# A change to a kernel

A Trainium2 kernel in raw Bass. Each change is traced through the code before it is run; then its result is given, and at the end why.

## The inputs

From the reference program:

~~~python
kernel_name = 'mk_xattn_ffn_d4_seqx_r8_4d8c52'
~~~

The reference program's inputs, by name, type and shape:

~~~text
x: float32 [2, 256, 128]
ctx_1024: float32 [2, 512, 128]
fside_BxS2_0: float32 [2, 512]
L0_xattn_w_out: float32 [128, 128]
L0_xattn_b_out: float32 [128]
L0_ffn_Wg: float32 [128, 8]
L0_ffn_alpha: float32 [8]
L0_ffn_ln_w: float32 [8, 128]
L0_ffn_ln_b: float32 [8, 128]
L0_ffn_fc1_w: float32 [8, 128, 512]
L0_ffn_fc1_b: float32 [8, 512]
L0_ffn_fc2_w: float32 [8, 512, 128]
L0_ffn_fc2_b: float32 [8, 128]
L1_xattn_Wq: float32 [128, 128]
L1_xattn_bq: float32 [128]
L1_xattn_Wk: float32 [128, 128]
L1_xattn_bk: float32 [128]
L1_xattn_Wv: float32 [128, 128]
L1_xattn_bv: float32 [128]
L1_xattn_Wo: float32 [128, 128]
L1_xattn_bo: float32 [128]
L1_ffn_index_b: int32 [256]
L1_ffn_index_t: int32 [256]
L1_ffn_sw1: float32 [64, 128]
L1_ffn_sb1: float32 [64]
L1_ffn_sw2: float32 [64, 128]
L1_ffn_sb2: float32 [64]
L1_ffn_sw3: float32 [128, 64]
L1_ffn_sb3: float32 [128]
L1_ffn_s_ln_g: float32 [64]
L1_ffn_s_ln_b: float32 [64]
L1_ffn_sg_w: float32 [1, 128]
L1_ffn_sg_b: float32 [1]
L1_ffn_eg_w: float32 [8, 128]
L1_ffn_eg_b: float32 [8]
L1_ffn_exp_bias: float32 [8]
L1_ffn_ew1: float32 [8, 64, 128]
L1_ffn_eb1: float32 [8, 64]
L1_ffn_ew2: float32 [8, 64, 128]
L1_ffn_eb2: float32 [8, 64]
L1_ffn_ew3: float32 [8, 128, 64]
L1_ffn_eb3: float32 [8, 128]
L1_ffn_sel_ln_g: float32 [64]
L1_ffn_sel_ln_b: float32 [64]
L2_xattn_Wq: float32 [128, 128]
L2_xattn_Wk: float32 [128, 128]
L2_xattn_Wv: float32 [128, 128]
L2_ffn_clip_x: float32 [1]
L2_ffn_clip_down: float32 [1]
L2_ffn_w_gate: float32 [352, 128]
L2_ffn_w_up: float32 [352, 128]
L2_ffn_w_down: float32 [128, 352]
L3_xattn_Wq: float32 [128, 16, 64]
L3_xattn_bq: float32 [16, 64]
L3_xattn_Wk: float32 [128, 16, 64]
L3_xattn_bk: float32 [16, 64]
L3_xattn_Wv: float32 [128, 16, 64]
L3_xattn_bv: float32 [16, 64]
L3_xattn_Wo: float32 [16, 64, 128]
L3_xattn_bo: float32 [128]
L3_ffn_ln1_w: float32 [128]
L3_ffn_ln2_w: float32 [128]
L3_ffn_wqkv: float32 [192, 128]
L3_ffn_wo: float32 [128, 128]
L3_ffn_gate_w: float32 [8, 128]
L3_ffn_w13: float32 [8, 512, 128]
L3_ffn_w2: float32 [8, 128, 256]
~~~

## The kernel

This version passes the check below. Parts that the changes do not touch are left out, as marked.

~~~python
from contextlib import ExitStack
import numpy as np
import concourse.bass as bass
from concourse import mybir
F32 = mybir.dt.float32
BF16 = mybir.dt.bfloat16
I32 = mybir.dt.int32
U32 = mybir.dt.uint32
ALU = mybir.AluOpType
ACT = mybir.ActivationFunctionType
AX_X = mybir.AxisListType.X
ABSMAX = bass.bass_isa.ReduceOp.absmax
P = 128
NT = 4
T = NT * P
B = 2
SQ = T // B
SK = 512
NK = B * SK
KT = NK // P
H = 16
HD = 8
NPART = 3
PAD = 96
MROW = PAD + 4 * NPART
# ... lines 26 to 33 left out
DH3 = 64
# ... lines 35 to 41 left out
COLS = dict(ln0_w=E, ln0_b=E, fc1_b=E * 4, gcol=5, bq3=8, bk3=8, rms1=1, rms2=1, maskk=KT,
            bsel=5 * NU, fc2_b=P, b9=P)
ROWS = dict(bo0=P, alpha=E, bq1=P, bk1=P, bv1=P, bo1=P, gb=NU, ebias=E, bo3=P,
            clip=2, bv3=1024)
# ... lines 46 to 50 left out
def columns(widths):
    at, out = 0, {}
    for name, width in widths.items():
        out[name] = (at, at + width)
        at += width
    return out, at
def mega_kernel(nc, d, out_dram):
    ctx = ExitStack()
    with ctx:
        def sb(name, shape, dt=F32):
            return ctx.enter_context(nc.sbuf_tensor(name, shape, dt))
        def sem(name):
            return ctx.enter_context(nc.semaphore(name))
        def pack(name, widths):
            at, width = columns(widths)
            t = sb(name, [P, width])
            return t, {k: t[:, a:b] for k, (a, b) in at.items()}
        const_t, C = pack("const_t", CONST)
        cols_t, CB = pack("cols_t", COLS)
        rows_t, RB = pack("rows_t", ROWS)
# ... lines 71 to 75 left out
        REP = sb("REP", [P, 4 * H * PAD], BF16)
        REPv = REP[:, :].rearrange("p (t h r) -> p t h r", t=4, h=H)
        VX = sb("VX", [P, 8192])
        Vaug = VX[:, 0:4096].rearrange("p (k h w) -> p k h w", k=KT, h=H)
# ... lines 80 to 83 left out
        V3 = Kst[:, :, :].rearrange("p h k -> p (h k)").bitcast(F32).rearrange("p (k n) -> p k n", k=KT)
# ... lines 85 to 90 left out
        W3 = REP[:, :].bitcast(F32).rearrange("p (m n) -> p m n", m=3)
# ... lines 92 to 103 left out
        V2 = FC[:, 5632:6656].rearrange("p (k n) -> p k n", k=KT)
# ... lines 105 to 119 left out
        SG = PR[:, 4096:5632].rearrange("p (c t) -> p c t", c=3)
        h2T = PR[:, 5632:7168].rearrange("p (c t) -> p c t", c=3)
        qrope = PR[:, 0:NT * 160].rearrange("p (t n) -> p t n", t=NT)
        qrot = PR[:, 1024:1024 + NT * 160].rearrange("p (t n) -> p t n", t=NT)
        x = sb("x", [P, NT, P])
        xn = sb("xn", [P, NT, P])
        scr = sb("scr", [P, 4 * T])
        lnT = scr[:, 0:T]
        zT = scr[:, T:2 * T]
        Onat = scr[:, 2 * T:3 * T].rearrange("p (t n) -> p t n", t=NT)
        OT = scr[:, 3 * T:4 * T]
        P3 = Qst[:, :, :].rearrange("p h t -> p (h t)").bitcast(F32).rearrange("p (s k) -> p s k", s=8)
        OT3b = [OT3, scr[:, :].rearrange("p (r q) -> p r q", r=8)]
        parts = sb("parts", [P, NPART, SK + SQ], BF16)
        rest = sb("rest", [P, T])
        ctxT = sb("ctxT", [P, NK])
        CTXN = PR[:, 0:1024].rearrange("p (k n) -> p k n", k=KT)
# ... lines 137 to 142 stand in the diff
        nhalf = sb("nhalf", [P, 64])
        rstd = sb("rstd", [P, 64])
        mxs = sb("mxs", [P, 2, 2, 4])
        mr = sb("mr", [P, 8])
        mp = sb("mp", [P, 2, 2, NPART, 4], BF16)
        rden = sb("rden", [P, 2, 4])
        warmth = sb("warmth", [P, 2])
        nm3 = sb("nm3", [P, 8])
        sum3 = sb("sum3", [P, 16])
        rsum3 = sb("rsum3", [P, 8])
        bq3s = sb("bq3s", [P, 8])
        lg = sb("lg", [P, NT, NU])
        v8 = sb("v8", [P, NT, E])
        i8 = sb("i8", [P, NT, E], U32)
        i8f = sb("i8f", [P, NT, E])
        gt = sb("gt", [P, NT, 8])
        oh = sb("oh", [P, 2, NT, E])
# ... lines 160 to 163 left out
        qs = sb("qs", [P, 48])
        ps = ctx.enter_context(nc.psum_tensor("ps", [P, 8, 512], F32))
        def bank(b, n=1):
            return ps[:, b:b + n, :].rearrange("p b n -> p (b n)")
        def bankb(b):
            return ps[:, b, :].bitcast(BF16)
        names = """ld_const ld_x ld_ctxT ld_ctx ld_cols ld_rows ld_sel ld_wa ld_wb ld_fc1 ld_fc2
            ld_w12 ld_w3s ld_b12 ld_w2 ld_wd ld_w3 ld_idx ld_w13 ld_w2e
            dve_done pool_done setup_dve setup_pool
            parts_ready rep_dve rep_act rep_pool rep_turned stack_dve stack_act
            var_ready rstd_ready xn_ready xn_turned lnT_ready
            smax_ready smax_read m_ready m_turned mrow_ready st_ready p_ready pv_ready ot_ready
            ot_turned o_ready onat_turned onatT_ready proj_ready x_ready
            kv1_ready kv1_read logit_ready comb_ready comb_turned combT_ready hd_ready
            h_ready act_ready y_ready y_added gate_exp gate_diff
            u_ready hh_ready silu_ready c_ready sq_ready var1_ready std1_ready z_ready z_turned zT_dve zT_act
            b9_ready b9_read
# ... lines 181 to 187 stand in the diff
        S = {n: sem(n) for n in names}
        s = type("Sems", (), S)
        block = ctx.enter_context(nc.Block())
        tiles = []
        for b in range(B):
            tiles += [("k", t, H) for t in range(4 * b, 4 * b + 4)] + [("q", t, H) for t in range(2 * b, 2 * b + 2)]
        tiles += [("k", t, H) for t in range(KT)] + [("Q", t, H) for t in range(NT)]
        for t in range(NT):
            tiles += [("4", t, KV3), ("r", t, H)]
        lots = []
        lots_till = []
        for n, (_, _, heads) in enumerate(tiles):
            for h in range(0, heads, 8):
                lots.append((n, h, min(8, heads)))
            lots_till.append(len(lots))
        PARTS_TILL = [n for n in range(4) for _ in range(2 if n % 2 else 4)] + [*range(4, 12)] + [12] * 4 \
            + [13] * 4 + [14] * 4
# ... lines 205 to 219 left out
        def stack_copy(eng, n, tl, h0, nh):
            kind, t, _ = tiles[tl]
            dst = {"k": Kst, "q": Qst, "Q": Qst, "r": Qst, "4": K4}[kind]
            src = bankb(lot_bank(n))[0:PAD, 0:nh * P].rearrange("p (h t) -> p h t", h=nh)
            to = dst[0:PAD, h0:h0 + nh, t * P:(t + 1) * P]
            return eng.tensor_copy(to, src) if eng is nc.vector else eng.copy(to, src)
        def spread(eng, n):
            kind, t, heads = tiles[n]
            j, done = {nc.gpsimd: (0, s.rep_pool), nc.scalar: (1, s.rep_act), nc.vector: (2, s.rep_dve)}[eng]
            at = {"k": P * (t % 4), "q": SK + P * (t % 2), "Q": P * t, "4": 160 * t + P, "r": 160 * t}[kind]
            eng.wait_ge(s.parts_ready, NPART * PARTS_TILL[n] + j + 1)
# ... lines 231 to 234 left out
            src = parts[:, j, at:at + heads * HD].rearrange("p (h o c) -> p h o c", h=heads, o=1)\
                .to_broadcast([P, heads, 3, HD])
            i = eng.copy(to, src) if eng is nc.scalar else eng.tensor_copy(to, src)
# ... lines 238 to 252 left out
        SCALES = [float(P) ** -0.5, float(HD) ** -0.5, float(HD) ** -0.5]
# ... lines 254 to 259 left out
        def v3_bank(n):
            return n % 3 if n < 12 else 6 + n % 2
# ... lines 262 to 267 left out
        def add_expert(dve, e, count, b0, y_base=0):
# ... lines 269 to 272 left out
            for t in range(NT):
                i = dve.scalar_tensor_tensor(out=x[:, t, :], in0=y[:, t, :], scalar=comb[:, t, e:e + 1],
                                             in1=x[:, t, :], op0=ALU.mult, op1=ALU.add)
            i.then_inc(s.y_added, 1)
        @block.sync
        def _(sp):
# ... lines 279 to 281 left out
            sp.dma_start(rows_t[:, :], d["rows"]).then_inc(s.ld_rows, 16)
            sp.dma_start(Kst[PAD:MROW, :, :], d["sel"]).then_inc(s.ld_sel, 16)
# ... lines 284 to 299 left out
            sp.dma_start(W3, d["w3"]).then_inc(s.ld_w3, 16)
# ... lines 301 to 307 left out
        def _(pool):
            chain = [0]
            def link(ins):
                chain[0] += 1
                ins.then_inc(s.pool_done, 1)
                pool.wait_ge(s.pool_done, chain[0])
            pool.memset(nhalf[:, :], -0.5).then_inc(s.setup_pool, 1)
            pool.memset(VX[:, 0:4096], 0.0).then_inc(s.setup_pool, 1)
            pool.wait_ge(s.setup_pool, 2)
            pool.memset(Vaug[:, :, :, HD:HD + 1], 1.0).then_inc(s.setup_pool, 1)
            def rstd_of(k):
                pool.wait_ge(s.var_ready, k + 1)
                link(pool.tensor_scalar(ve[:, 0:NT], mv[:, :, 1], EPS, None, ALU.add))
                pool.tensor_tensor(rstd[:, 0:NT], ve[:, 0:NT], nhalf[:, 0:NT], ALU.pow)\
                    .then_inc(s.rstd_ready, 1)
            pool.wait_ge(s.setup_dve, 1)
            spread(pool, 0)
            spread(pool, 1)
            rstd_of(0)
            for n in range(2, 12):
                spread(pool, n)
# ... lines 329 to 334 stand in the diff
                spread(pool, n)
            rstd_of(3)
# ... lines 337 to 353 stand in the diff
                for c in range(3):
# ... lines 355 to 370 stand in the diff
            pool.memset(REP[:, :].bitcast(F32), 0.0).then_inc(s.setup_pool, 1)
            pool.wait_ge(s.setup_pool, 5)
            for n in PHASE_TILES[2]:
                spread(pool, n)
            rstd_of(10)
        @block.scalar
        def _(act):
            def ln_out(k):
                act.wait_ge(s.xn_turned, TURNS.index(k) + 1)
                dst = zT if k == 2 else lnT
                if k in (9, 10):
                    w = CB["rms1"] if k == 9 else CB["rms2"]
                    act.activation(dst[:, :], bank(0), ACT.Copy, scale=w).then_inc(s.lnT_ready, 1)
                else:
                    act.copy(dst[:, :], bank(0)).then_inc(s.lnT_ready, 1)
            def attention(a):
                scale = SCALES[a]
                for step in range(G + 5):
                    g = step - 2
                    n_units = (UNIT[a + 1] - UNIT[a]) // G
                    for part in range(2):
                        if 0 <= g < G:
                            for u in range(part * n_units // 2, (part + 1) * n_units // 2):
# ... lines 394 to 398 left out
                                act.activation(PRg[:, g % 2, u * 1024:u * 1024 + width],
                                               bank(3 + 2 * (n % 2), 2)[:, 0:width], ACT.Exp,
                                               scale=scale).then_inc(s.p_ready, 1)
                        if part == 0 and 0 <= step - 1 < G:
# ... lines 403 to 406 left out
                            act.copy(Qst[PAD:MROW, h0:h0 + 4, b * SQ:(b + 1) * SQ],
                                     bankb(2)[0:12, 0:SQ].unsqueeze(1).to_broadcast([12, 4, SQ]))\
                               .then_inc(s.mrow_ready, 1)
                    if 0 <= step - 3 < G:
# ... lines 411 to 414 left out
                        act.copy(OT[:, (m % 2) * SQ:(m % 2 + 1) * SQ], bank(7)[:, (m % 2) * SQ:(m % 2 + 1) * SQ])\
# ... lines 416 to 418 left out
            def queries3(r):
                act.wait_ge(s.q3_ready, r + 1)
                act.activation(Q3[:, r, :], bank(O_BANKS[r % 2]), ACT.Identity,
                               bias=bq3s[:, r:r + 1], scale=float(DH3) ** -0.5).then_inc(s.q3_out, 1)
            def attention3():
                for n in range(PAIRS3 + LAG):
                    m = n - LAG
                    for half in range(2):
                        if m >= 0:
                            g, c, qt, _, _ = pair3(m)
                            act.wait_ge(s.t3_ready, 2 * m + half + 1)
                            if m % 4 == 0 and half == 0 and g >= 2:
                                act.wait_ge(s.pv3_ready, g - 1)
                            to = PRg[:, g % 2, (2 * c + half) * 1024:(2 * c + half + 1) * 1024]\
                                .rearrange("p (k q) -> p k q", k=4)
                            act.copy(to[:, :, qt * P:(qt + 1) * P],
                                     bank(T_BANKS[half]).rearrange("p (k q) -> p k q", k=4))\
                                .then_inc(s.pt3_ready, 1)
                        if n < PAIRS3:
                            i = 2 * n + half
                            act.wait_ge(s.nm3_ready, i + 1)
                            if n >= 4:
                                act.wait_ge(s.t3_ready, 2 * (n - 4) + half + 1)
                            act.activation(P3[:, i % 8, :], bank(S_BANKS[n % 2][half]), ACT.Exp,
# ... lines 443 to 446 left out
            def onat_out(n):
                act.wait_ge(s.onat_turned, n + 1)
                act.copy(OT[:, :], bank(0)).then_inc(s.onatT_ready, 1)
# ... lines 450 to 461 left out
            for e in range(E):
                for c in range(4):
# ... lines 464 to 467 left out
                    act.activation(actT[:, e % 2, c, :], bank(c), ACT.Gelu_apprx_tanh,
                                   bias=CB["fc1_b"][:, n:n + 1]).then_inc(s.act_ready, 1)
# ... lines 470 to 472 left out
                    spread_and_stack(act, [], [K1[e - 2]])
            spread_and_stack(act, [K1[E - 1]], K1[E - 2:E])
            ln_out(3)
            spread_and_stack(act, PHASE_TILES[1][8:12], PHASE_TILES[1][8:12])
            warm(ACT.Exp)
            attention(1)
            onat_out(1)
            ln_out(4)
            act.wait_ge(s.logit_ready, 2)
            act.wait_ge(s.gate_diff, 2)
            act.activation(comb[:, :, :], lg[:, :, :], ACT.Exp, scale=-1.0).then_inc(s.gate_exp, 1)
            act.wait_ge(s.gate_diff, 3)
            act.activation(gt[:, :, 1], gt[:, :, 0], ACT.Exp).then_inc(s.gate_exp, 1)
            for t in range(NT):
                act.wait_ge(s.hh_ready, t + 1)
                act.activation(SL[:, t, :, :], HH[:, t, :, 0:H1], ACT.Silu).then_inc(s.silu_ready, 1)
            def values3(n0, n1):
# ... lines 490 to 496 stand in the diff
                act.activation(SL[:, 2 * half:2 * half + 2, :, :], U[:, 2 * half:2 * half + 2, 0:NU, :],
                               ACT.Square).then_inc(s.sq_ready, 1)
            warm(ACT.Sqrt)
            values3(6, 9)
            act.wait_ge(s.var1_ready, 1)
            act.activation(rstd[:, 0:NT * NU], ve[:, 0:NT * NU], ACT.Sqrt).then_inc(s.std1_ready, 1)
            values3(9, 12)
            for n in range(4):
                act.wait_ge(s.kv2_ready, n + 1)
                to = KT2[:, n * 512:(n + 1) * 512] if n < 2 else \
                    V2[:, 4 * n - 8:4 * n - 4, :].rearrange("p k n -> p (k n)")
                act.copy(to, bank(6 + n % 2)).then_inc(s.kv2_read, 1)
            for r in range(1, 5, 2):
                act.wait_ge(s.z_turned, r + 1)
                act.activation(ZT[:, r, :], bank(r), ACT.Copy, scale=CB["gcol"][:, r:r + 1])\
                    .then_inc(s.zT_act, 1)
            def keys3(n0, n1):
                for n in range(n0, n1):
                    act.wait_ge(s.k3_ready, n + 1)
                    act.activation(K3[:, n // 2, (n % 2) * 512:(n % 2 + 1) * 512], bank(k3_bank(n)),
                                   ACT.Identity, bias=CB["bk3"][:, n // 2:n // 2 + 1]).then_inc(s.k3_act, 1)
            keys3(0, 4)
            ln_out(5)
            act.wait_ge(s.ld_rows, 16)
            act.activation(qs[:, 8:10], RB["clip"], ACT.Exp, scale=-1.0).then_inc(s.clip_exp, 1)
            for t in range(NT):
                act.wait_ge(s.nm2_ready, t + 1)
                act.activation(P2[:, t, :], bank(t), ACT.Exp, bias=qs[:, 16 + t:17 + t],
                               accum_out=qs[:, 20 + t:21 + t]).then_inc(s.p2_ready, 1)
            for t in range(NT):
                act.wait_ge(s.p2_turned, t + 1)
                act.copy(PT2[:, t, :, :].rearrange("p k q -> p (k q)"), bank(4 + t))\
# ... lines 529 to 531 left out
            for n in range(3):
                act.wait_ge(s.wq_turned, n + 1)
                if n < 2:
                    i = act.copy(wgT[:, n, :, :].rearrange("p c n -> p (c n)"), bankb(1 + n)[:, 0:3 * P])
                else:
                    act.copy(wdT[:, 0:2, :].rearrange("p c n -> p (c n)"), bankb(3)[:, 0:2 * P])
                    i = act.copy(wdT[0:I2R, 2, :], bankb(3)[0:I2R, 2 * P:3 * P])
# ... lines 539 to 541 left out
            act.copy(xqT[:, :], bankb(0)[:, 0:T]).then_inc(s.xqT_ready, 1)
            act.wait_ge(s.scales_ready, 1)
            for c in range(3):
                n = P if c < 2 else I2R
                act.wait_ge(s.g2_ready, 2 * c + 1)
                act.activation(SG[0:n, c, :], bank(c)[0:n, :], ACT.Silu, scale=qs[0:n, 28 + c:29 + c])\
# ... lines 548 to 551 left out
            act.wait_ge(s.bq3_ready, 1)
# ... lines 553 to 572 left out
        def _(dve):
            chain = [0]
            def link(ins):
                chain[0] += 1
                ins.then_inc(s.dve_done, 1)
                dve.wait_ge(s.dve_done, chain[0])
            told = {}
            def signal(ins, name):
                told[name] = told.get(name, 0) + 1
                ins.then_inc(S[name], 1)
                dve.wait_ge(S[name], told[name])
            def normalise(k, to=xn, keep=None):
# ... lines 585 to 596 left out
                for t in range(NT):
                    i = dve.tensor_scalar(to[:, t, :], src[:, t, :], mv[:, t, 0:1], rstd[:, t:t + 1],
                                          ALU.subtract, ALU.mult)
                i.then_inc(s.xn_ready, 1)
            def rms_normalise(k):
                for t in range(NT):
                    i = dve.tensor_tensor_reduce(out=rest[:, t * P:(t + 1) * P], in0=x[:, t, :],
                                                 in1=x[:, t, :], scale=1.0 / P, scalar=0.0, op0=ALU.mult,
                                                 op1=ALU.add, accum_out=mv[:, t, 1:2])
# ... lines 606 to 611 left out
            def split(src, at, n):
# ... lines 613 to 616 left out
                r = rest[:, 0:n]
                signal(dve.tensor_copy(parts[:, 0, at:at + n], src), 'parts_ready')
                link(dve.tensor_tensor(r, src, parts[:, 0, at:at + n], ALU.subtract))
                signal(dve.tensor_copy(parts[:, 1, at:at + n], r), 'parts_ready')
                link(dve.tensor_tensor(r, r, parts[:, 1, at:at + n], ALU.subtract))
                signal(dve.tensor_copy(parts[:, 2, at:at + n], r), 'parts_ready')
            def max_bank(a, g, u):
# ... lines 624 to 634 left out
                i.then_inc(s.smax_read, 1)
# ... lines 636 to 639 left out
            def attention(a):
                n_banks = (MAXB[a + 1] - MAXB[a]) // G
                for step in range(G + 4):
                    for part in range(8):
                        if step < G:
                            for u in range(part * n_banks // 8, (part + 1) * n_banks // 8):
                                max_bank(a, step, u)
                        g = step - 4
                        if 0 <= g < G:
# ... lines 649 to 652 left out
                            if part == 2:
                                dve.wait_ge(s.ot_turned, groups(a, g) + 1)
                                mark = marked(dve.reciprocal(rden[:, :, :].unsqueeze(3), o[:, :, :, HD:HD + 1]))
                            elif part == 3:
# ... lines 657 to 660 left out
                    if step < G:
# ... lines 662 to 664 left out
                        dve.wait_ge(s.smax_read, MAXB[a] + (step + 1) * n_banks)
# ... lines 666 to 668 left out
                        link(dve.scalar_tensor_tensor(out=r, in0=m, scalar=-1.0, in1=to[:, :, 0, :],
                                                      op0=ALU.mult, op1=ALU.subtract))
                        link(dve.tensor_copy(to[:, :, 1, :], r))
                        dve.tensor_tensor(to[:, :, 2, :], r, to[:, :, 1, :], ALU.subtract)\
                            .then_inc(s.m_ready, 1)
            def attention3():
                def scale_pair(m):
                    dve.wait_ge(s.p3_ready, 2 * m + 2)
                    at = 2 * m % 16
                    mark = marked(dve.reciprocal(rsum3[:, at % 8:at % 8 + 2], sum3[:, at:at + 2]))
                    dve.wait_ge(s.dve_done, mark)
                    for half in range(2):
                        i = (2 * m + half) % 8
# ... lines 682 to 688 left out
                for n in range(PAIRS3 + PV3 + 4):
                    if n < PAIRS3:
                        for half in range(2):
                            i = 2 * n + half
# ... lines 693 to 695 left out
                            dve.tensor_reduce(nm3[:, i % 8:i % 8 + 1], bank(S_BANKS[n % 2][half]), AX_X, ALU.max,
# ... lines 697 to 699 left out
                    g, part = divmod(n - PV3 - 4, 4)
                    if 0 <= g < G and part == 0:
                        out3(g)
            def project(n, last=True):
                dve.wait_ge(s.proj_ready, n + 1)
                i = dve.tensor_tensor(x[:, :, :], x[:, :, :],
                                      bank(1).rearrange("p (t n) -> p t n", t=NT), ALU.add)
                signal(i, 'x_ready') if last else link(i)
            def add_row(row):
                link(dve.tensor_tensor(x[:, :, :], x[:, :, :],
                                       RB[row].unsqueeze(1).to_broadcast([P, NT, P]), ALU.add))
# ... lines 711 to 723 left out
            def mix(j0, j1):
# ... lines 725 to 728 left out
                link(dve.tensor_tensor(comb[:, :, 0:E], oh[:, 0, :, :], oh[:, 1, :, :], ALU.add))
# ... lines 730 to 748 left out
            dve.wait_ge(s.ld_rows, 16)
# ... lines 750 to 759 left out
            signal(dve.tensor_tensor(gt[:, :, 0], v8[:, :, 1], v8[:, :, 0], ALU.subtract), 'gate_diff')
            one_hots(2)
            dve.wait_ge(s.gate_exp, 1)
            link(dve.tensor_scalar(gt[:, :, 2], gt[:, :, 1], 1.0, None, ALU.add))
# ... lines 764 to 766 left out
            signal(dve.tensor_tensor(comb[:, :, 0:E], comb[:, :, 0:E],
                                   RB["alpha"].unsqueeze(1).to_broadcast([P, NT, E]), ALU.mult), 'comb_ready')
            dve.wait_ge(s.lnT_ready, 2)
            def indexed_tokens():
                dve.wait_ge(s.ld_idx, 16)
                link(dve.tensor_copy(idf[:, 0:2, :], idx[:, :, :]))
                for j, n in ((0, B), (1, SQ)):
                    i = dve.tensor_scalar(idf[:, 2 + j, :], idf[:, j, :], 0.0, float(n), ALU.is_lt, ALU.mult)
                link(i)
                link(dve.tensor_tensor(idf[:, 0:2, :], idf[:, 0:2, :], idf[:, 2:4, :], ALU.add))
                for b in range(B):
                    i = dve.tensor_scalar(idf[:, 2 + b, :], idf[:, 0, :], float(b), None, ALU.is_equal)
# ... lines 779 to 785 left out
            def hidden_input(e):
                if e >= 2:
                    dve.wait_ge(s.h_ready, 4 * (e - 1))
                dve.tensor_scalar(hdT[:, e % 2, :], zT[:, :], CB["ln0_w"][:, e:e + 1],
                                  CB["ln0_b"][:, e:e + 1], ALU.mult, ALU.add).then_inc(s.hd_ready, 1)
            def keys_values(t):
                dve.wait_ge(s.kv1_ready, t + 1)
                kv = bank(6)
                dve.tensor_tensor(Vaug[:, t, :, 0:HD], kv[:, P:2 * P].rearrange("p (h c) -> p h c", h=H),
                                  RB["bv1"].rearrange("p (h c) -> p h c", h=H), ALU.add)
                signal(dve.tensor_tensor(Onat[:, t % 4, :], kv[:, 0:P], RB["bk1"], ALU.add), 'kv1_read')
# ... lines 797 to 817 left out
            dve.wait_ge(s.y_added, E)
            signal(dve.tensor_tensor(x[:, :, :], x[:, :, :], bank(3).rearrange("p (t n) -> p t n", t=NT),
                                   ALU.add), 'x_ready')
            normalise(3)
            spread_and_stack(dve, [], [K1[E - 1]])
            dve.wait_ge(s.q2_ready, 1)
            link(dve.tensor_tensor(Onat[:, :, :], bank(2).rearrange("p (t n) -> p t n", t=NT),
                                   RB["bq1"].unsqueeze(1).to_broadcast([P, NT, P]), ALU.add))
            split(Onat.rearrange("p t n -> p (t n)"), 0, T)
            spread_and_stack(dve, PHASE_TILES[1][8:12], PHASE_TILES[1][8:12])
            add_row("bo1")
            dve.wait_ge(s.ld_w2, 16)
            for m, name in enumerate(("gate2", "up2")):
                i = dve.tensor_reduce(qs[:, 32 + 3 * m:35 + 3 * m],
                                      WD2[name].rearrange("p (c n) -> p c n", c=3), AX_X, ALU.max,
                                      apply_absolute_value=True)
            i = dve.tensor_reduce(qs[:, 38:39], WD2["down2"], AX_X, ALU.max, apply_absolute_value=True)
# ... lines 835 to 840 stand in the diff
            dve.wait_ge(s.logit_ready, 2)
            signal(dve.tensor_tensor(lg[:, :, :], bank(7)[:, 0:NT * NU].rearrange("p (t e) -> p t e", t=NT),
                                   RB["gb"].unsqueeze(1).to_broadcast([P, NT, NU]), ALU.add), 'gate_diff')
            def hidden(t):
                dve.wait_ge(s.u_ready, t + 1)
                dve.tensor_tensor(HH[:, t, :, :].rearrange("p u n -> p (u n)"),
                                  bank(3 * (t % 2), 3)[:, 0:NU * P], b12, ALU.add)\
                    .then_inc(s.hh_ready, 1)
            dve.wait_ge(s.ld_b12, 16)
            dve.wait_ge(s.gate_exp, 2)
            link(dve.tensor_scalar(comb[:, :, :], comb[:, :, :], 1.0, None, ALU.add))
            link(dve.reciprocal(lg[:, :, :], comb[:, :, :]))
            link(dve.tensor_tensor(comb[:, :, 0:E], lg[:, :, 0:E],
                                   RB["ebias"].unsqueeze(1).to_broadcast([P, NT, E]), ALU.add))
            top8(comb)
            one_hots(1)
            link(dve.tensor_tensor(oh[:, 1, :, :], oh[:, 0, :, :], lg[:, :, 0:E], ALU.mult))
            link(dve.reduce_sum(gt[:, :, 3:4], oh[:, 1, :, :], AX_X))
            signal(dve.tensor_tensor(gt[:, :, 0], gt[:, :, 3], lg[:, :, E], ALU.subtract), 'gate_diff')
            hidden(0)
            dve.wait_ge(s.gate_exp, 3)
            link(dve.tensor_scalar(gt[:, :, 2], gt[:, :, 1], 1.0, None, ALU.add))
            link(dve.reciprocal(gt[:, :, 2], gt[:, :, 2]))
            link(dve.tensor_tensor(gt[:, :, 1], gt[:, :, 1], gt[:, :, 2], ALU.mult))
            link(dve.tensor_scalar(gt[:, :, 2], gt[:, :, 2], -1.0, None, ALU.add))
            dve.tensor_tensor(gt[:, :, 2], gt[:, :, 2], tmask[:, :], ALU.mult)
            link(dve.tensor_tensor(gt[:, :, 1], gt[:, :, 1], tmask[:, :], ALU.mult))
            link(dve.tensor_scalar(comb[:, :, E], gt[:, :, 2], 1.0, None, ALU.add))
            signal(dve.tensor_tensor(comb[:, :, 0:E], oh[:, 0, :, :],
# ... lines 870 to 882 left out
            link(dve.tensor_reduce(m9, U[:, :, 0:NU, :], AX_X, ALU.add))
            link(dve.tensor_scalar(m9, m9, 1.0 / H1, None, ALU.mult))
            for t in range(NT):
                i = dve.tensor_tensor(U[:, t, 0:NU, :], U[:, t, 0:NU, :],
                                      m9[:, t, :].unsqueeze(2).to_broadcast([P, NU, H1]), ALU.subtract)
# ... lines 888 to 892 left out
            dve.tensor_tensor(b9s[:, :], bank(7)[0:NU, 0:P], CB["b9"][0:NU, :], ALU.add).then_inc(s.b9_read, 1)
            dve.wait_ge(s.c_ready, 2)
            for half in range(2):
                dve.wait_ge(s.sq_ready, half + 1)
                i = dve.tensor_reduce(m9[:, 2 * half:2 * half + 2, :], SL[:, 2 * half:2 * half + 2, :, :],
                                      AX_X, ALU.add)
            link(i)
            dve.tensor_scalar(m9, m9, 1.0 / H1, EPS, ALU.mult, ALU.add).then_inc(s.var1_ready, 1)
# ... lines 901 to 908 left out
            for r in range(0, 5, 2):
                dve.wait_ge(s.z_turned, r + 1)
                dve.tensor_scalar(ZT[:, r, :], bank(r), CB["gcol"][:, r:r + 1], None, ALU.mult)\
                    .then_inc(s.zT_dve, 1)
            dve.wait_ge(s.y_ready, E + 2)
            signal(dve.tensor_tensor(x[:, :, :], x[:, :, :], bank(5).rearrange("p (t n) -> p t n", t=NT),
                                   ALU.add), 'x_ready')
            normalise(5)
            dve.wait_ge(s.q2_ready, 2)
            dve.tensor_copy(rest[:, :], bank(1)).then_inc(s.q2_read, 1)
            for t in range(NT):
                dve.wait_ge(s.s2_ready, t + 1)
                dve.tensor_reduce(qs[:, 16 + t:17 + t], bank(t), AX_X, ALU.max, negate=True)\
                    .then_inc(s.nm2_ready, 1)
            dve.wait_ge(s.p2_ready, NT)
            link(dve.reciprocal(qs[:, 24:28], qs[:, 20:24]))
            dve.wait_ge(s.y_ready, E + 3)
            for t in range(NT):
                i = dve.scalar_tensor_tensor(out=x[:, t, :], in0=bank(0)[:, t * P:(t + 1) * P],
                                             scalar=qs[:, 24 + t:25 + t], in1=x[:, t, :],
                                             op0=ALU.mult, op1=ALU.add)
            signal(i, 'x_ready')
            def quantise(dst, src, inv, tmp):
                link(dve.tensor_scalar(tmp, src, inv, ROUND, ALU.mult, ALU.add))
                link(dve.tensor_scalar(tmp, tmp, -ROUND, QMAX, ALU.add, ALU.min))
                return dve.tensor_scalar(dst, tmp, -QMAX - 1.0, None, ALU.max)
            dve.wait_ge(s.clip_exp, 1)
            link(dve.tensor_scalar(qs[:, 8:10], qs[:, 8:10], 1.0, None, ALU.add))
            link(dve.reciprocal(qs[:, 8:10], qs[:, 8:10]))
            link(dve.tensor_scalar(qs[:, 8:10], qs[:, 8:10], 1.0 / QMAX, None, ALU.mult))
            normalise(6)
            dve.wait_ge(s.xn_ready, 7)
            dve.tensor_reduce(qs[:, 0:1], xn_f, AX_X, ALU.max, apply_absolute_value=True)\
                .then_inc(s.ax_ready, 1)
            dve.wait_ge(s.ax_all, 1)
            link(dve.tensor_tensor(qs[:, 4:5], qs[:, 1:2], qs[:, 8:9], ALU.mult))
            link(dve.reciprocal(qs[:, 5:6], qs[:, 4:5]))
            quantise(xqi[:, :, :].rearrange("p t n -> p (t n)"), xn_f, qs[:, 5:6], rest[:, :])\
                .then_inc(s.xq_ready, 1)
            link(dve.tensor_scalar(qs[:, 28:31], qs[:, 32:35], qs[:, 4:5], None, ALU.mult))
            dve.memset(h2T[:, 2, :], 0.0)
            dve.memset(qs[:, 26:27], 0.0)
            signal(dve.tensor_scalar(qs[:, 12:15], qs[:, 35:38], qs[:, 4:5], None, ALU.mult), 'scales_ready')
            for c in range(3):
# ... lines 953 to 955 left out
                i = dve.scalar_tensor_tensor(out=h2T[0:n, c, :], in0=bank(3 + c)[0:n, :],
                                             scalar=qs[0:n, 12 + c:13 + c], in1=SG[0:n, c, :],
                                             op0=ALU.mult, op1=ALU.mult)
                link(i)
                i = dve.tensor_reduce(qs[0:n, 24 + c:25 + c], h2T[0:n, c, :], AX_X, ALU.max,
                                      apply_absolute_value=True)
            link(i)
            h2f = h2T.rearrange("p c t -> p (c t)")
            dve.tensor_reduce(qs[:, 2:3], qs[:, 24:27], AX_X, ALU.max).then_inc(s.ax_ready, 1)
            dve.wait_ge(s.ax_all, 2)
            link(dve.tensor_tensor(qs[:, 6:7], qs[:, 3:4], qs[:, 9:10], ALU.mult))
            link(dve.reciprocal(qs[:, 7:8], qs[:, 6:7]))
            quantise(hqT[:, :, :].rearrange("p c t -> p (c t)"), h2f, qs[:, 7:8], h2f)\
                .then_inc(s.hq_ready, 1)
            link(dve.tensor_tensor(qs[:, 10:11], qs[:, 38:39], qs[:, 6:7], ALU.mult))
            dve.wait_ge(s.y2_ready, 1)
            dve.tensor_scalar(rest[:, :], bank(6), qs[:, 10:11], None, ALU.mult).then_inc(s.y2_read, 1)
# ... lines 973 to 979 stand in the diff
            attention3()
            dve.wait_ge(s.proj_ready, 3)
            signal(dve.tensor_tensor(x[:, :, :], x[:, :, :], bank(1).rearrange("p (t n) -> p t n", t=NT),
                                   ALU.add), 'x_ready')
            x_f = x[:, :, :].rearrange("p t n -> p (t n)")
            normalise(8, x, keep=zT)
            dve.wait_ge(s.xn_ready, 9)
            rms_normalise(9)
            link(dve.memset(V4[:, :, :, :], 0.0))
            dve.memset(V4[:, :, :, HD:HD + 1], 1.0)
            cos4 = C["cos"].rearrange("p (t c) -> p t c", t=NT)
            sin4 = C["sin"].rearrange("p (t c) -> p t c", t=NT)
            for pair in range(2):
                dve.wait_ge(s.qkv_ready, pair + 1)
                src = bank(1 + pair)[:, 0:384].rearrange("p (t n) -> p t n", t=2)
                for j in range(2):
                    t = 2 * pair + j
# ... lines 997 to 1008 left out
                link(dve.tensor_tensor(q2, q2, qrot[:, 2 * pair:2 * pair + 2, :], ALU.add))
# ... lines 1010 to 1018 left out
            link(dve.tensor_tensor(x_f, x_f, zT, ALU.add))
            def route():
# ... lines 1021 to 1023 left out
                signal(dve.tensor_tensor(lg[:, :, 0:E], lg[:, :, 0:E], gt[:, :, 0:1].to_broadcast([P, NT, E]),
                                       ALU.subtract), 'gate_diff')
# ... lines 1026 to 1032 left out
                link(dve.tensor_tensor(gt[:, :, 0], v8[:, :, 0], v8[:, :, 1], ALU.add))
# ... lines 1034 to 1051 left out
        def _(pe):
# ... lines 1053 to 1058 left out
            def stack(tile_range):
                for n, (tl, h0, nh) in enumerate(lots):
# ... lines 1061 to 1067 left out
                    for h in range(nh):
                        i = pe.transpose(bankb(lot_bank(n))[0:PAD, h * P:(h + 1) * P],
                                         REPv[:, tl % 4, h0 + h, :], identb[:, :])
                    i.then_inc(s.rep_turned, 1)
            def scores_max(a, g, part):
                b, h0 = group_heads(a, g)
                n_banks = (MAXB[a + 1] - MAXB[a]) // G
                for u in range(part * n_banks // 4, (part + 1) * n_banks // 4):
                    n = MAXB[a] + g * n_banks + u
                    if n >= 2:
                        pe.wait_ge(s.smax_read, n - 1)
                    if a < 2:
                        q0, h = b * SQ + (u // 4) * P, h0 + u % 4
                        i = pe.matmul(bank(n % 2), Qst[0:PAD, h, q0:q0 + P], Kst[0:PAD, h, b * SK:(b + 1) * SK],
                                      start=True, stop=True)
                    elif u == 0:
                        for c in range(4):
                            o = bank(n % 2)[:, c * P:(c + 1) * P]
                            pe.matmul(o, Qst[0:PAD, h0 + c, b * SQ:b * SQ + P], K4[0:PAD, h0 // 4, b * SQ:b * SQ + P],
                                      start=True, stop=False)
                            i = pe.matmul(o, identb[:, :], maskb[:, 0, :], start=False, stop=True)
                    else:
                        for c in range(2):
                            h = h0 + 2 * (u - 1) + c
                            o = bank(n % 2)[:, c * SQ:(c + 1) * SQ]
                            pe.matmul(o, Qst[0:PAD, h, b * SQ + P:(b + 1) * SQ], K4[0:PAD, h0 // 4, b * SQ:(b + 1) * SQ],
# ... lines 1094 to 1096 left out
            def scores_exp(a, g, part):
# ... lines 1098 to 1100 left out
                for u in range(part * n_units // 4, (part + 1) * n_units // 4):
# ... lines 1102 to 1112 left out
                    elif u == 0:
                        for c in range(0, 4, 2):
                            ok = o[:, c * SQ:(c + 2) * SQ].rearrange("p (c q) -> p c q", c=2)
                            pe.matmul(ok, K4[0:PAD, h0 // 4, b * SQ:b * SQ + P],
                                      Qst[0:PAD, h0 + c:h0 + c + 2, b * SQ:(b + 1) * SQ], start=True, stop=False)
# ... lines 1118 to 1123 left out
                    else:
                        ok = o[:, 0:512].rearrange("p (c q) -> p c q", c=4)
                        pe.matmul(ok, K4[0:PAD, h0 // 4, b * SQ + P:(b + 1) * SQ],
                                  Qst[0:PAD, h0:h0 + 4, b * SQ + P:(b + 1) * SQ], start=True, stop=False)
# ... lines 1128 to 1181 left out
            def attention(a):
                for step in range(G + 4):
                    for part in range(4):
                        if step < G:
                            scores_max(a, step, part)
# ... lines 1187 to 1189 left out
                        if 0 <= step - 2 < G:
                            scores_exp(a, step - 2, part)
                        if part == 0 and 0 <= step - 4 < G:
                            turn_out(a, step - 4)
                        if part == 2 and 0 <= step - 1 < G:
                            turn_max(a, step - 1)
                        if part and 0 <= step - 3 < G:
                            probs_values(a, step - 3, ([], [0], [1], [2, 3])[part])
            def queries3(r):
                if r >= 2:
                    pe.wait_ge(s.q3_out, r - 1)
                pe.matmul(bank(O_BANKS[r % 2]), W3[:, 0, r * P:(r + 1) * P], lnT[:, :], start=True, stop=True)\
                    .then_inc(s.q3_ready, 1)
            def attention3():
                def scores_pair(n):
# ... lines 1205 to 1207 left out
                    if n < PAIRS3 // 2:
                        pe.wait_ge(s.q3_out, r + 1)
                    q0 = b * SQ + qt * P
                    for half in range(2):
                        d0 = DH3 * half
                        pe.matmul(bank(S_BANKS[n % 2][half]), Q3[d0:d0 + DH3, r, q0:q0 + P],
                                  K3[d0:d0 + DH3, r, b * SK:(b + 1) * SK], start=True, stop=True)\
                            .then_inc(s.s3_ready, 1)
                def turn_pair(m):
                    for half in range(2):
                        i = 2 * m + half
                        pe.wait_ge(s.scaled3_ready, i + 1)
                        if m >= 1:
                            pe.wait_ge(s.pt3_ready, i - 1)
                        for k in range(4):
                            ins = pe.transpose(bank(T_BANKS[half])[:, k * P:(k + 1) * P],
                                               P3[:, i % 8, k * P:(k + 1) * P], ident)
                        ins.then_inc(s.t3_ready, 1)
                def values_part(g, part):
# ... lines 1227 to 1233 stand in the diff
                    pr = PRg[:, g % 2, :]
                    r = part // 2
                    for k in (2 * (part % 2), 2 * (part % 2) + 1):
                        for c in range(2):
                            pv = pe.matmul(bank(O_BANKS[g % 2])[DH3 * c:DH3 * (c + 1), r * SQ:(r + 1) * SQ],
                                           V3[:, 4 * b + k, DH3 * (h0 + 2 * r + c):DH3 * (h0 + 2 * r + c + 1)],
                                           pr[:, (2 * r + c) * 1024 + k * SQ:(2 * r + c) * 1024 + (k + 1) * SQ],
                                           start=(k == 0), stop=(k == 3))
                    if part == 3:
                        pv.then_inc(s.pv3_ready, 1)
                for n in range(PV3 + 4 * G):
                    if n < PAIRS3:
                        scores_pair(n)
                    if n < 6:
                        queries3(n + 2)
                    if 0 <= n - LAG < PAIRS3:
                        turn_pair(n - LAG)
# ... lines 1251 to 1253 left out
            def project(n, a, w):
                pe.wait_ge(s.o_ready, (a + 1) * G)
                for t in range(NT):
                    i = pe.transpose(bank(0)[:, t * P:(t + 1) * P], Onat[:, t, :], ident)
                i.then_inc(s.onat_turned, 1)
                pe.wait_ge(s.onatT_ready, min(n, 2) + 1)
                for t in range(NT):
                    i = pe.matmul(bank(1)[:, t * P:(t + 1) * P], OT[:, t * P:(t + 1) * P], w, start=True, stop=True)
                i.then_inc(s.proj_ready, 1)
            def project3():
                for t in range(NT):
                    pe.wait_ge(s.o3_ready, G // 2 if t < 2 else G)
                    for r in range(8):
                        i = pe.matmul(bank(1)[:, t * P:(t + 1) * P],
                                      OT3b[t // 2][:, r, (t % 2) * P:(t % 2 + 1) * P],
                                      WD["wo3"][:, r * P:(r + 1) * P], start=(r == 0), stop=(r == 7))
# ... lines 1270 to 1280 stand in the diff
            pe.wait_ge(s.setup_dve, 4)
            stack(PHASE_TILES[0])
            stacked(pe, PHASE_TILES[0][-1])
            pe.wait_ge(s.ld_sel, 32)
            attention(0)
            pe.wait_ge(s.ld_wa, 16)
            project(0, 0, WA["wo0"])
            pe.wait_ge(s.ld_ctxT, 16)
            keep_busy(4, 5)
            turn_xn(1)
            pe.wait_ge(s.lnT_ready, 1)
            for t in range(NT):
                i = pe.matmul(bank(2)[:, t * E:(t + 1) * E], lnT[:, t * P:(t + 1) * P], WA["wg0"],
                              start=True, stop=True)
            i.then_inc(s.logit_ready, 1)
            turn_xn(2)
# ... lines 1297 to 1342 left out
            for t in range(NT):
                i = pe.matmul(bank(3)[:, t * P:(t + 1) * P], combT[0:E, t * P:(t + 1) * P],
                              CB["fc2_b"][0:E, :], start=True, stop=True)
# ... lines 1346 to 1381 left out
            for r in range(5):
                i = pe.matmul(bank(7)[0:NU, 0:P], CB["bsel"][:, r * NU:(r + 1) * NU], w3s[:, r, :],
# ... lines 1384 to 1399 left out
            pe.wait_ge(s.v3_act, 12)
# ... lines 1401 to 1417 left out
            def keys3(n0, n1):
                for n in range(n0, n1):
                    if n >= 4:
                        pe.wait_ge(s.k3_act, n - 3 if n < 14 else n - 1)
                    r, half = n // 2, n % 2
                    pe.matmul(bank(k3_bank(n)), W3[:, 1, r * P:(r + 1) * P], ctxT[:, half * 512:(half + 1) * 512],
                              start=True, stop=True).then_inc(s.k3_ready, 1)
# ... lines 1425 to 1432 left out
            for t in range(NT):
                pe.matmul(bank(t), rest[:, t * P:(t + 1) * P], KT2[:, (t // 2) * SK:(t // 2 + 1) * SK],
# ... lines 1435 to 1446 left out
            pe.wait_ge(s.k3_act, 4)
# ... lines 1448 to 1470 left out
            pe.wait_ge(s.k3_act, 12)
# ... lines 1472 to 1477 left out
            pe.wait_ge(s.k3_act, 16)
# ... lines 1479 to 1484 left out
            for t in range(NT):
                i = pe.transpose(bank(7)[:, t * P:(t + 1) * P], rest[:, t * P:(t + 1) * P], ident)
# ... lines 1487 to 1492 left out
            pe.wait_ge(s.v3_act, 16)
# ... lines 1494 to 1543 left out
def kernel(**inputs):
# ... lines 1545 to 1566 left out
    sel = np.zeros((4 * NPART, H, NK), bfloat16)
    onesel = np.zeros((P, 4, P), bfloat16)
    for c in range(4):
        sel[c::4, c::4] = 1
        onesel[PAD + c:MROW:4, c] = 1
# ... lines 1572 to 1576 left out
    cols = pack(COLS, dict(
        ln0_w=a["L0_ffn_ln_w"].T, ln0_b=a["L0_ffn_ln_b"].T, fc1_b=chunks(a["L0_ffn_fc1_b"]), gcol=gcol,
        bq3=a["L3_xattn_bq"].reshape(8, P).T, bk3=a["L3_xattn_bk"].reshape(8, P).T,
        rms1=a["L3_ffn_ln1_w"], rms2=a["L3_ffn_ln2_w"], maskk=a["fside_BxS2_0"].reshape(KT, P).T, bsel=bsel,
        fc2_b=on_top(a["L0_ffn_fc2_b"]), b9=on_top(np.concatenate([a["L1_ffn_eb3"], a["L1_ffn_sb3"][None]], 0))))
    rows = pack(ROWS, dict(
# ... lines 1583 to 1586 left out
        bv3=row(a["L3_xattn_bv"])))
# ... lines 1588 to 1594 left out
    arrays = {
        "const": const, "cols": cols, "rows": rows, "sel": sel, "onesel": onesel,
        "x": a["x"].reshape(NT, P, P).transpose(1, 0, 2),
        "ctx": a["ctx_1024"].reshape(KT, P, P).transpose(1, 0, 2),
# ... lines 1599 to 1628 left out
~~~

## The check

Each version is built for the chip and then run in the instruction-level simulator with its race detector on. The run must end, and the outputs must be finite and agree with the reference within bounds. A version can fail by a data race, a semaphore race, a deadlock, NaN or inf, wrong values, a read of memory that it has not written, or a refusal by the build. The simulator fills memory that was never written with NaN and refuses most reads of bytes that still belong to an earlier tile.

## Change 1, to the kernel above

~~~diff
--- before.py
+++ after.py
@@ -137,6 +137,8 @@
         identb = sb("identb", [P, P], BF16)
         maskb = sb("maskb", [P, 2, P], BF16)
         onesel = sb("onesel", [P, 4, P], BF16)
+        bvp = sb("bvp", [PAD, 1024], BF16)
+        onebv = sb("onebv", [PAD, P], BF16)
         st6 = sb("st6", [P, NT, 6])
         mv = sb("mv", [P, NT, 2])
         ve = sb("ve", [P, 64])
@@ -181,7 +183,7 @@
             kv2_ready kv2_read q2_ready q2_read s2_ready nm2_ready p2_ready p2_turned pt2_ready
             wscale_ready wq_ready wq_turned wq_read ax_ready ax_all scales_ready clip_exp xq_ready xq_turned
             xqT_ready g2_ready sg_ready hq_ready y2_ready y2_read y2_turned
-            k3_ready k3_act v3_ready v3_act v3_biased q3_ready q3_out bq3_ready
+            k3_ready k3_act v3_ready v3_act bv_ready q3_ready q3_out bq3_ready
             s3_ready nm3_ready p3_ready scaled3_ready t3_ready pt3_ready pv3_ready o3_ready
             qkv_ready
             stored""".split()
@@ -329,6 +331,22 @@
             pool.wait_ge(s.ld_ctx, 16)
             pool.tensor_copy(Vaug[:, :, :, 0:HD], CTXN.rearrange("p k (h c) -> p k h c", h=H))\
                 .then_inc(s.setup_pool, 1)
+            def split_value_bias():
+                pool.memset(onebv[:, :], 0.0)
+                for half in range(2):
+                    at = slice(512 * half, 512 * half + 512)
+                    link(pool.tensor_copy(bvp[:, at], RB["bv3"][0:PAD, at]))
+                    link(pool.tensor_tensor(rest[0:PAD, :], RB["bv3"][0:PAD, at], bvp[:, at], ALU.subtract))
+                    link(pool.tensor_copy(bvp[32:64, at], rest[32:64, :]))
+                    link(pool.tensor_copy(bvp[64:PAD, at], rest[64:PAD, :]))
+                    link(pool.tensor_tensor(rest[64:PAD, :], rest[64:PAD, :], bvp[64:PAD, at], ALU.subtract))
+                    link(pool.tensor_copy(bvp[64:PAD, at], rest[64:PAD, :]))
+                for part in range(NPART):
+                    pool.memset(onebv[32 * part:32 * part + 1, :], 1.0).then_inc(s.bv_ready, 1)
+                    pool.wait_ge(s.bv_ready, part + 1)
+            pool.wait_ge(s.ld_rows, 16)
+            pool.wait_ge(s.smax_read, 8)
+            split_value_bias()
             rstd_of(1)
             rstd_of(2)
             for n in K1:
@@ -337,17 +355,10 @@
             for n in PHASE_TILES[1][8:12]:
                 spread(pool, n)
             rstd_of(4)
-            def bias_values(k):
-                pool.wait_ge(s.v3_act, 2 * k + 2)
-                link(pool.tensor_tensor(V3[:, k, :], V3[:, k, :], RB["bv3"], ALU.add))
-                pool.tensor_scalar(V3[:, k, :], V3[:, k, :], CB["maskk"][:, k:k + 1], None, ALU.mult)\
-                    .then_inc(s.v3_biased, 1)
             def quantise(dst, src, inv, tmp):
                 link(pool.tensor_scalar(tmp, src, inv, ROUND, ALU.mult, ALU.add))
                 link(pool.tensor_scalar(tmp, tmp, -ROUND, QMAX, ALU.add, ALU.min))
                 return pool.tensor_scalar(dst, tmp, -QMAX - 1.0, None, ALU.max)
-            bias_values(0)
-            bias_values(1)
             rstd_of(5)
             pool.wait_ge(s.wscale_ready, 1)
             for m, name in enumerate(("gate2", "up2")):
@@ -355,16 +366,14 @@
                     link(quantise(wq2i[:, m, c, :], WD2[name][:, c * P:(c + 1) * P],
                                   qs[:, 40 + 3 * m + c:41 + 3 * m + c], h2T[:, 0, 0:P]))
             quantise(wd2i[:, :], WD2["down2"], qs[:, 46:47], h2T[:, 0, 0:I2]).then_inc(s.wq_ready, 1)
+            pool.partition_all_reduce(qs[:, 47:48], nhalf[:, 0:1], P, ABSMAX)
             rstd_of(6)
             for i in range(2):
                 pool.wait_ge(s.ax_ready, i + 1)
                 pool.partition_all_reduce(qs[:, 1 + 2 * i:2 + 2 * i], qs[:, 2 * i:2 * i + 1], P, ABSMAX)\
                     .then_inc(s.ax_all, 1)
                 pool.wait_ge(s.ax_all, i + 1)
-            bias_values(2)
             rstd_of(7)
-            for k in range(3, KT):
-                bias_values(k)
             rstd_of(8)
             rstd_of(9)
             pool.wait_ge(s.proj_ready, 3)
@@ -490,7 +499,8 @@
                 for n in range(n0, n1):
                     k, half = n // 2, n % 2
                     act.wait_ge(s.v3_ready, n + 1)
-                    act.copy(V3[:, k, half * 512:(half + 1) * 512], bank(v3_bank(n))).then_inc(s.v3_act, 1)
+                    act.activation(V3[:, k, half * 512:(half + 1) * 512], bank(v3_bank(n)), ACT.Copy,
+                                   scale=CB["maskk"][:, k:k + 1]).then_inc(s.v3_act, 1)
             values3(0, 6)
             for half in range(2):
                 act.wait_ge(s.c_ready, half + 1)
@@ -835,6 +845,7 @@
             link(i)
             link(dve.tensor_scalar(qs[:, 32:39], qs[:, 32:39], 1.0 / QMAX, None, ALU.mult))
             dve.reciprocal(qs[:, 40:47], qs[:, 32:39]).then_inc(s.wscale_ready, 1)
+            signal(dve.tensor_scalar(bq3s[:, :], CB["bq3"], float(DH3) ** -0.5, None, ALU.mult), 'bq3_ready')
             attention(1)
             project(1)
             normalise(4)
@@ -973,7 +984,6 @@
             dve.wait_ge(s.y2_turned, 1)
             signal(dve.tensor_tensor(x[:, :, :], x[:, :, :], bank(7).rearrange("p (t n) -> p t n", t=NT),
                                    ALU.add), 'x_ready')
-            signal(dve.tensor_scalar(bq3s[:, :], CB["bq3"], float(DH3) ** -0.5, None, ALU.mult), 'bq3_ready')
             normalise(7)
             dve.wait_ge(s.xn_ready, 8)
             add_row("bo3")
@@ -1227,7 +1237,6 @@
                     b, h0 = group_heads(2, g)
                     if part == 0:
                         pe.wait_ge(s.pt3_ready, 8 * (g + 1))
-                        pe.wait_ge(s.v3_biased, 4 * (b + 1))
                         pe.wait_ge(s.q3_out, 8)
                         if g >= 2:
                             pe.wait_ge(s.o3_ready, g - 1)
@@ -1270,11 +1279,14 @@
                 i.then_inc(s.proj_ready, 1)
             def values3(n0, n1):
                 for n in range(n0, n1):
+                    if n == 0:
+                        pe.wait_ge(s.bv_ready, NPART)
                     if n >= 3:
                         pe.wait_ge(s.v3_act, n - 2 if n < 14 else n - 1)
                     pe.matmul(bank(v3_bank(n)), ctxT[:, (n // 2) * P:(n // 2 + 1) * P],
-                              W3[:, 2, (n % 2) * 512:(n % 2 + 1) * 512], start=True, stop=True)\
-                        .then_inc(s.v3_ready, 1)
+                              W3[:, 2, (n % 2) * 512:(n % 2 + 1) * 512], start=True, stop=False)
+                    pe.matmul(bank(v3_bank(n)), onebv[:, :], bvp[:, (n % 2) * 512:(n % 2 + 1) * 512],
+                              start=False, stop=True).then_inc(s.v3_ready, 1)
             def keep_busy(n, b):
                 for _ in range(n):
                     pe.matmul(bank(b), ident, ctxT[:, 0:SK], start=True, stop=True)
~~~

### Trace

1. Hunks in order.
 - Tensors: adds `bvp` [96,1024] BF16 (2048 bytes a partition) and `onebv` [96,128] BF16 (256 bytes).
 - Names: `v3_biased` goes, `bv_ready` comes.
 - Pool, early: `split_value_bias` after waits on `ld_rows` and `smax_read` 8. It touches `onebv`, `bvp`, `RB["bv3"]`, `rest[0:96]`.
 - Pool, later: `bias_values` and all its calls go, and a `partition_all_reduce` into `qs[:, 47:48]` comes.
 - ACT `values3`: the copy becomes a Copy activation with scale `maskk`.
 - DVE: the `bq3s` write moves from before `normalise(7)` to before `attention(1)`.
 - PE: the `v3_biased` wait goes. `values3` gains a `bv_ready` wait and a second matmul into banks 0 to 2, then 6 and 7.

2. Space. The growth is 2304 bytes a partition. Several tensors are in left-out lines, so the total cannot be formed, and no printed line shows it near the limit.

3. Arithmetic of the split. For half 0, `at` is 0:512. `bvp[0:96]` gets the bf16 of the bias, and `rest[0:96]` gets bias minus that. `bvp[32:64]` gets the bf16 of the remainder, and so does `bvp[64:96]`. `rest[64:96]` then loses that second part, and `bvp[64:96]` gets the third. Rows 0, 32 and 64 therefore hold the high, middle and low parts. Half 1 repeats with 512:1024, which fits `rest`'s 512 columns because both slices are 512 wide. `onebv` is 1 at rows 0, 32 and 64 and 0 elsewhere, so `onebv.T @ bvp` adds the three parts to every output row. Rows such as 1 or 33 of `bvp` are finite and meet zeros. The bias row must be present on partitions 0 to 95; the removed code added `RB["bv3"]` over all 128 partitions, so each of them had to hold it.

4. Order inside Pool. Does a consumer read another core's unfinished bytes? The Trainium skill (GPSIMD engine reference) warns that consecutive Pool instructions are no barrier between cores. Every copy and subtract here is in `link`, which waits on its own increment, and each reads the same partitions it writes. The first `pool.memset(onebv[:, :], 0.0)` has no semaphore. Row 32 belongs to one core, which runs its share of the memset first, and twelve linked instructions stand between. Each of those completes only when all eight cores have signalled, so the zero fill is over before the first 1.0 is written.

5. `bv_ready`. Pool increments it three times, waiting for 1, 2 and 3. PE waits for `NPART` = 3 at `n == 0`, before the first use. Only Pool increments it, so value 3 means all three rows; `bvp` was finished before by linked instructions. All 16 PE trips follow that wait.

6. `rest` is the riskiest. Who else uses it while Pool writes? DVE's `split` uses `rest[:, 0:n]`. `PARTS_TILL` gives splits 0 to 3 for tiles 0 to 11, all in phase 0. In attention 0 a group has 8 score banks (u//4 in 0..1, u%4 in 0..3), and `smax_read` comes from DVE inside `max_bank`. Value 8 therefore comes after the phase 0 splits in DVE's order, and each remainder in `split` is closed by `link` or `signal`. The earlier side is ordered. In attention 0 the printed DVE lines write `rden`, `r` and `to`; that `r` is assigned in left-out lines 662 to 664, and `mr` [P,8] stands ready for it beside `mp`.

7. `rest`, later side. The next DVE use is the split of K1 keys or `indexed_tokens`-era work, after `dve.wait_ge(s.lnT_ready, 2)`. `lnT_ready` 2 needs xn of a later normalisation, which needs `rstd_ready` 2 from `rstd_of(1)`. Pool runs `rstd_of(1)` after the whole of `split_value_bias`, whose writes are linked. A K1 split cannot begin before Pool has left `rest`. This closes.

8. Can the new Pool waits hang? `smax_read` 8 needs PE's attention 0, which needs tiles 0 to 11 spread; Pool's share is in `spread(pool, 0)` through 11, ahead of the wait. The Vaug copy, `setup_pool` 4, is also ahead. `ld_rows` comes from a `dma_start` issued just before the `sel` load, and PE waits `ld_sel` before attention 0. Nothing in attention 0 asks Pool for `rstd_of(1)`. No cycle.

9. `setup_pool` counts: nhalf 1, VX 2, Vaug ones 3, Vaug copy 4, REP 5. The new memsets increment `bv_ready` instead, so `wait_ge(s.setup_pool, 5)` still holds.

10. The second matmul. `onebv` [96,128] and `bvp` [96,512] start at partition 0, K = 96, output [128,512], one bank. Both operands are bf16. The first has `start=True, stop=False`, the second `start=False, stop=True` over the same columns. The PSUM page says the first clears and sets the bits and the second adds where they are set, in fp32. PE matmuls complete in program order and nothing is between them. The increment is on the second, so ACT cannot read early. Bank reuse: n = 3 waits `v3_act` 1 for bank 0; n = 12 uses bank 6; n = 14 waits 13, meaning n = 12 was read. Unchanged.

11. ACT. `ACT.Copy` with a [P,1] scale on a bank is the form of `ln_out`. The result is (ctx·W + bias)·mask, as before. `maskk` lies in the same `cols_t` as `fc1_b`, which ACT already reads in the Gelu activations of layer 0, long before. The width of V3 is 8·1024 fp32, the 32768 bytes of Kst.

12. Removed wait. `values_part` reads V3 in both halves. PE has `pe.wait_ge(s.v3_act, 16)` at line 1493, and 16 is every ACT write. The call of `attention3` is in left-out lines after it or thereabouts. Besides, `pt3_ready` in part 0 comes from ACT's own queue, where transposed probabilities need `q3_ready` work after `act.wait_ge(s.bq3_ready, 1)`. V3 has no other writer now.

13. Did `bias_values` guard later Pool writes? The quantise scratch `h2T[:, 0, 0:P]` is in PR. It still follows `rstd_of(5)`, which waits for `var_ready` 6, from DVE after `y_ready` E+2, `sq_ready` 2 and `c_ready`. ACT's Silu and Square are before `sq_ready` 2. The REP memset still follows `proj_ready` 3, which is after every W3 matmul.

14. `partition_all_reduce` into column 47: `qs` has 48 columns, DVE writes 40:47, quantise reads 46:47, and nobody printed reads 47. `nhalf` was written under `setup_pool` 2. The result 0.5 is finite. No cross-core read follows.

15. `bq3s`. It is its own tensor; DVE reads `CB["bq3"]` after having used `CB["ln0_w"]`. ACT waits for `bq3_ready` 1, which is now met earlier, with one increment in all. The `signal` count stays 1.

16. Weighing. The riskiest new access is Pool's write of `rest[0:96]` beside DVE's `split`. It is closed in front by `pool.wait_ge(s.smax_read, 8)` and behind by `rstd_of(1)`. The bias sum, the accumulation flags and the removed wait all close as well. What remains open is only in left-out lines. The forecast is a pass.

Verdict before the run: it passes the check (chance of passing: 87 in 100).

### Result

The version passed the check. It also gave the right result on a Trainium2 chip.

## Why change 1 passed

A near version failed with a data race:

~~~text
RaceCondition: Serialization hazard (Pool instruction with Q7 core 0 writing SBUF partitions 32-47 then Pool instruction with Q7 core 2 writing SBUF partitions 32-47): the earlier instruction is Pool instruction #38 and engine Pool is only synchronized with Pool instructions through #36 when the current instruction issues; two Q7 cores both reading, or both writing, the same 16 SBUF partitions at the same time can corrupt data and hang the Pool engine (seen on trn2 hardware). Make the Pool engine wait for the earlier instruction's completion before it issues the current one.
Earlier instruction:
[cut]
~~~

From that version to this one:

~~~diff
--- before.py
+++ after.py
@@ -344,4 +344,5 @@
                 for part in range(NPART):
                     pool.memset(onebv[32 * part:32 * part + 1, :], 1.0).then_inc(s.bv_ready, 1)
+                    pool.wait_ge(s.bv_ready, part + 1)
             pool.wait_ge(s.ld_rows, 16)
             pool.wait_ge(s.smax_read, 8)
~~~

The easiest place to break is the end of `split_value_bias`. `pool.memset(onebv[32 * part:32 * part + 1, :], 1.0)` starts at partition 0, 32 or 64. In a Pool compute instruction the Q7 cores are counted from the operand's start partition (a settled fact, visible in the message), so core 0 serves partitions 32-47 in the memset that starts at 32. An instruction starting at partition 0 over all 128 partitions gives those partitions to core 2.

The passing version follows each memset with `pool.wait_ge(s.bv_ready, part + 1)`, so nothing later on Pool issues while one is in flight. The near version lacks only that line. Its message names core 0, then core 2, both writing 32-47, with Pool synchronised through #36 while #38 is open. Instruction #38 is likely the memset at 32. The later one is likely the `ve[:, 0:NT]` write in `rstd_of(1)`: its wait is on `var_ready`, which says nothing about the memsets. The message does not name the operands.

Earlier start changes, such as `bvp[0:96]` to `bvp[32:64]`, are covered by `link`. The unlinked zero fill starts at 0 like the copy after it, and twelve linked instructions precede the memsets. The `rest` writes are fenced by `smax_read` 8 in front and `rstd_of(1)` behind.

The trace in hindsight. The forecast was right, but step 5 read the decisive `pool.wait_ge(s.bv_ready, part + 1)` only as a count for PE, and step 16 ranked `rest` as riskiest. The core hazard after the memsets was never tested.

Step 4 is false in "Row 32 belongs to one core": core 2 serves row 32 in the zero fill starting at 0, core 0 in the memset starting at 32. Its other argument holds, since six links in each of two trips make twelve.

Step 12 placed the `attention3` call by a guess among left-out lines, and steps 2 and 6 leaned on left-out lines. The pass settles the doubts about space, the `rest` overlap and the removed `v3_biased` wait for the checker.

To carry over. When Pool instructions are added whose start partitions differ from those of their Pool neighbours, map the Q7 cores from each operand's start. Check that a wait or an explicit drain on Pool covers the earlier instruction before another core also reads, or also writes, the same 16 partitions.
